# A change to a kernel

A Trainium2 kernel in Tile for eight cores. Each change is traced through the code before it is run; then its result is given, and at the end why.

## The inputs

From the reference program:

~~~python
kernel_name = 'mk_xattn_ffn_d1_seqx_r2_861f9f'
~~~

The reference program's inputs, by name, type and shape, before any split over the cores:

~~~text
x: bfloat16 [2, 2048, 512]
ctx_1024: bfloat16 [2, 77, 512]
L0_xattn_Wq: bfloat16 [512, 512]
L0_xattn_bq: bfloat16 [512]
L0_xattn_Wk: bfloat16 [512, 512]
L0_xattn_bk: bfloat16 [512]
L0_xattn_Wv: bfloat16 [512, 512]
L0_xattn_bv: bfloat16 [512]
L0_xattn_Wo: bfloat16 [512, 512]
L0_xattn_bo: bfloat16 [512]
L0_ffn_w_gate: bfloat16 [1408, 512]
L0_ffn_w_up: bfloat16 [1408, 512]
L0_ffn_w_down: bfloat16 [512, 1408]
~~~

## The kernel

This version passes the check below. Lines that stand in the diff are not repeated here, as marked.

~~~python
import numpy as np
import ml_dtypes
import concourse.bass as bass
from concourse import mybir
from concourse.libnrt import get_dma_mask_from_physical, logical_to_physical_core_id
BF = mybir.dt.bfloat16
F32 = mybir.dt.float32
F16 = mybir.dt.float16
U16 = mybir.dt.uint16
A = mybir.AluOpType
AF = mybir.ActivationFunctionType
X = mybir.AxisListType.X
_ALL = ("core_a", "core_b", "hbm")
GROUP = [list(range(8))]
P = 128
NT = 4
D = 512
S = 77
H = 16
# ... lines 20 to 25 stand in the diff
    return {
        "x": ("core_a", ("core_b", "hbm"), None),
        "ctx_1024": ("core_a", None, None),
        "L0_xattn_Wq": blk,
        "L0_xattn_Wk": blk,
        "L0_xattn_Wv": blk,
        "L0_xattn_Wo": blk,
        "L0_ffn_w_gate": rows,
        "L0_ffn_w_up": rows,
        "L0_ffn_w_down": rows,
    }
def kernel(tc, ins, outs):
    nc = tc.nc
    v, act, pe, pool = nc.vector, nc.scalar, nc.tensor, nc.gpsimd
    out = outs[0]
    x = ins["x"]
    cst_np = np.zeros((P, 128 + 4 * S + 32), np.float32)
    cst_np[:, 0:128] = np.eye(P)
    for g in range(4):
        for m in range(4):
            cst_np[32 * g + m, 128 + m * S:128 + (m + 1) * S] = -1.0
        cst_np[32 * g:32 * g + 32, 128 + 4 * S:] = np.eye(32)
    tri = np.where(np.arange(S)[None, :] > np.arange(P)[:, None], -1e30, 0.0)
    mask_np = np.zeros((8, P, 4, S), np.float32)
    for r in (0, 4):
        mask_np[r, :, 0, :] = tri
        for g in range(4):
            for c in range(3):
                mask_np[r, 32 * g:32 * g + 32, 1 + c, :] = tri[32 * c:32 * c + 32]
    cst_d = nc.inline_tensor(cst_np.astype(ml_dtypes.bfloat16), name="cst_c")
    mask_d = nc.inline_tensor(mask_np.reshape(8, P, 4 * S).astype(ml_dtypes.bfloat16), name="mask_c")
# ... lines 57 to 69 stand in the diff
        ident = cst[:, 0:128]
        negsel = cst[:, 128:128 + 4 * S].rearrange("p (m s) -> p m s", m=4)
        id32 = cst[:, 128 + 4 * S:]
        xt = cp.tile([P, NT, D], BF, name="xt")
        wa = cp.tile([P, 4, 256], BF, name="wa")
# ... lines 75 to 81 stand in the diff
        eps = cp.tile([P, 1], F32, name="eps")
# ... lines 83 to 112 stand in the diff
        pool.memset(vaug[:, :, 32:33], 1.0)
# ... lines 114 to 168 stand in the diff
            wall = wall_a[i // 2]
# ... lines 170 to 436 stand in the diff
~~~

## The check

Each version is built for the chip and then run in the instruction-level simulator with its race detector on. The run must end, and the outputs must be finite and agree with the reference within bounds. A version can fail by a data race, a semaphore race, a deadlock, NaN or inf, wrong values, a read of memory that it has not written, or a refusal by the build. The simulator fills memory that was never written with NaN and refuses most reads of bytes that still belong to an earlier tile. Tile gives a tile its slot at its first write; tiles of one tag take their slots in the order in which the code first writes them, while other ready work may be reordered; a deadlock over slots is found when the kernel is built.

## Change 1, to the kernel above

~~~diff
--- before.py
+++ after.py
@@ -20,6 +20,25 @@
 SB = 2.0 ** 14
 RND = 1.5 * 2.0 ** 32
 EPS = 1e-5
+LPOOL = ()
+HPOOL = ()
+ORDER = """
+ta0 ta1 bn0 tac0 bn1 ag0 bn2 sq0 ag1 rc0 bn3 sq1 ct ta2 xl0 ctc ag3 ta3 rc1 ag2 xt0 xl1 sq3 sq2 tac1 rc3 xt1
+rc2 xl3 xc0 xl2 xt3 wr0 xc1 xt2 xc3 K xc2 ex wr1 Q3 xb1 ws0 kc ws1 wi0 Q0 xb2 qc3 wi1 wm0 xb3 W wm1 qc0 wc1 wm2
+xb0 S3 vc Q2 wR0 mx32 wc0 mx30 Q1 qc2 wQ1 mx31 wm3 S0 qc1 wQ0 wR1 mx33 wQ2 S1 mx03 mx01 wt1 mx13 mx00 mt3 wt0
+wtc1 mx10 mx02 mc3 wtc0 mx12 E3 mx11 wQ3 S2 X31 X33 mx23 mt0 mx22 X32 mt1 mx20 X30 wd mx21 mc1 mc0 V30 wdc V31
+nr30 E1 nm30 nr31 nm31 mt2 X12 o3 mc2 X13 E2 oc3 X10 O3 X11 X21 X22 E0 X20 lb3 xr3 la3 X23 lv3 V10 lp3 X03 V11
+nr10 V20 X02 nm10 V21 ln3 nr11 X00 nr20 nm11 X01 nr21 nm20 o1 xn3 nm21 V00 V01 oc1 nr00 o2 La3 si O1 nm00 Lb3
+nr01 Lc3 nm01 oc2 Ld3 o0 Le3 xr1 O2 lb1 oc0 Lf3 la1 lv1 lp1 l3 xr2 lb2 O0 lc3 ln1 la2 lv2 xn1 lp2 G320 La1 xr0
+G300 lb0 sg32 Lb1 G311 ln2 la0 Lc1 sg30 lv0 Ld1 xn2 lp0 G301 Le1 Lf1 G331 ln0 gm30 xn0 La2 l1 G321 lc1 La0 G330
+Lb2 gm32 Lc2 G121 Lb0 sg33 Ld2 Lc0 G111 Le2 Ld0 G101 gm33 Le0 Ha31 G120 G131 Lf0 sg12 Hb31 Lf2 G100 Hc31 gm12
+G110 Hd31 sg10 He31 G130 gm10 sg11 Hf31 l0 sg13 l2 gm11 G310 lc0 gm13 lc2 Ha10 G031 sg31 Ha11 G200 G210 gm31
+sg20 Hb11 Hb10 Ha30 G230 sg21 G221 Hc10 sg23 Hb30 Hc11 G020 Hd10 Hd11 G201 He10 sg02 Hc30 G211 He11 Hd30 G001
+Hf11 gm21 G021 gm20 He30 G220 Ha20 G000 gm02 sg22 Hf30 G231 sg00 Hb20 gm22 h31 Hc20 gm23 h30 hc31 Hd20 G010
+Ha21 hc30 G030 sg01 gm00 D301 He20 sg03 Hb21 Hf10 G011 Hc21 Hf20 h11 gm01 h10 hc11 Hd21 h20 Ha00 D300 hc10 D310
+gm03 hc20 Hb00 He21 D10 Hc00 Ha01 Hf21 D20 Hd00 Hb01 yo30 Hc01 h21 He00 Hd01 D11 hc21 Hf00 He01 Hf01 h00 yo1
+D21 hc00 h01 yo2 D00 hc01 D01 D311 yo0 yo31
+"""
 def input_shard_spec():
     rows = (_ALL, None)
     blk = (("core_b", "hbm"), "core_a")
@@ -57,13 +76,10 @@
     from contextlib import ExitStack
     with ExitStack() as st:
         cp = st.enter_context(tc.sbuf_pool(name="const", bufs=1))
-        wk = st.enter_context(tc.sbuf_pool(name="work", bufs=2))
-        bank = st.enter_context(tc.psum_pool(name="bank", bufs=6))
-        mm = st.enter_context(tc.psum_pool(name="mm", bufs=2))
+        bank = st.enter_context(tc.psum_pool(name="bank", bufs=8))
         def bankt():
             return bank.tile([P, 512], F32, name="bankt")
-        def mmt():
-            return mm.tile([P, 512], F32, name="mmt")
+        mmt = bankt
         def trt():
             return bankt()[:].bitcast(BF)
         cst = cp.tile([P, 128 + 4 * S + 32], BF, name="cst")
@@ -75,7 +91,7 @@
         ctx = cp.tile([S, D], BF, name="ctx")
         bqk = cp.tile([8, 128], BF, name="bqk")
         bvb = cp.tile([S, D], BF, name="bvb")
-        bop = cp.tile([P, D], BF, name="bop")
+        bob = cp.tile([P, D], BF, name="bob")
         mask = cp.tile([P, 4, S], BF, name="mask")
         w = cp.tile([P, 2240], BF, name="w")
         gu = w[:, 0:1536].rearrange("p (g k) -> p g k", g=3)
@@ -83,30 +99,29 @@
         scr = cp.tile([P, 1], F32, name="scr")
         v.memset(eps[:], EPS)
         wg, wu, wd = ins["L0_ffn_w_gate"], ins["L0_ffn_w_up"], ins["L0_ffn_w_down"]
-        act.dma_start(out=cst[:], in_=cst_d[:, :])
-        for i, n in enumerate(("Wq", "Wk", "Wv", "Wo")):
-            nc.sync.dma_start(out=wa[:, i, :], in_=ins["L0_xattn_" + n][:, :])
-        for t in range(0, NT, 2):
-            act.dma_start(out=xt[:, t:t + 2, :], in_=x[0, t * P:(t + 2) * P, :].rearrange("(t p) d -> p t d", p=P))
+        act.dma_start(out=wa[:, 0, :], in_=ins["L0_xattn_Wq"][:, :])
         act.activation(scr[:], eps[:], AF.Sqrt)
+        nc.sync.dma_start(out=cst[:], in_=cst_d[:, :])
+        nc.sync.dma_start(out=wa[:, 1, :], in_=ins["L0_xattn_Wk"][:, :])
+        for t0, t1 in ((0, 1), (1, 2), (2, 4)):
+            nc.sync.dma_start(out=xt[:, t0:t1, :], in_=x[0, t0 * P:t1 * P, :].rearrange("(t p) d -> p t d", p=P))
+        nc.sync.dma_start(out=ctx[:], in_=ins["ctx_1024"][0])
+        for i, b in enumerate(("bq", "bk")):
+            nc.sync.dma_start(out=bqk[4 * i:4 * i + 4, :], in_=ins["L0_xattn_" + b][:].rearrange("(m p) -> m p", m=4))
+        nc.sync.dma_start(out=wa[:, 2, :], in_=ins["L0_xattn_Wv"][:, :])
+        nc.sync.dma_start(out=wa[:, 3, :], in_=ins["L0_xattn_Wo"][:, :])
         pool.memset(w[96:128, 1024:1536], 0.0)
-        pool.memset(bop[:], 0.0)
         nc.sync.dma_start(out=gu[:, 0, :], in_=wg[0:128, :])
         nc.sync.dma_start(out=gu[0:48, 1, :], in_=wg[128:176, :])
         nc.sync.dma_start(out=gu[48:128, 1, :], in_=wu[0:80, :])
         nc.sync.dma_start(out=gu[0:96, 2, :], in_=wu[80:176, :])
-        nc.sync.dma_start(out=ctx[:], in_=ins["ctx_1024"][0])
-        for i, b in enumerate(("bq", "bk")):
-            nc.sync.dma_start(out=bqk[4 * i:4 * i + 4, :], in_=ins["L0_xattn_" + b][:].rearrange("(m p) -> m p", m=4))
+        pid = nc.sync.partition_id()
+        nc.sync.dma_start(out=mask[:].rearrange("p c s -> p (c s)"),
+                          in_=mask_d[bass.ds(pid, 1), :, :].rearrange("o p s -> (o p) s"))
         nc.sync.dma_start(out=w[0:64, 1536:2240], in_=wd[:, 0:704])
         nc.sync.dma_start(out=w[64:128, 1536:2240], in_=wd[:, 704:1408])
         nc.sync.dma_start(out=bvb[:], in_=ins["L0_xattn_bv"][:].unsqueeze(0).broadcast_to([S, D]))
-        nc.sync.dma_start(out=bop[0:1, :], in_=ins["L0_xattn_bo"][:].unsqueeze(0))
-        pid = nc.sync.partition_id()
-        nc.sync.dma_start(out=mask[:].rearrange("p c s -> p (c s)"),
-                          in_=mask_d[bass.ds(pid, 1), :, :].rearrange("o p s -> (o p) s"))
-        ones = cp.tile([P, 128], BF, name="ones")
-        pool.memset(ones[:], 1.0)
+        nc.sync.dma_start(out=bob[:], in_=ins["L0_xattn_bo"][:].unsqueeze(0).broadcast_to([P, D]))
         mhalf = cp.tile([P, 1], F32, name="mhalf")
         pool.memset(mhalf[:], -0.5)
         vaug = cp.tile([S, H, 33], BF, name="vaug")
@@ -114,55 +129,41 @@
         mx = cp.tile([P, NT, 4, 32], BF, name="mx")
         pool.memset(mx[:], 0.0)
         eng = mybir.EngineType
-        slab_a = [cp.tile([P, 512], BF, name=f"slab_a{j}") for j in range(2)]
-        wall_a = [cp.tile([P, 8, 512], BF, name=f"wall_a{j}") for j in range(2)]
-        for j in range(2):
-            ps = trt()
-            for i in range(2):
-                for c in range(2):
-                    k = (i * 2 + c) * 128
-                    pe.transpose(ps[:, k:k + 128], wa[:, 2 * j + i, c * 128:(c + 1) * 128], ident)
-            act.copy(slab_a[j][:], ps[:, 0:512])
+        rot = st.enter_context(tc.sbuf_pool(name="rot", bufs=3))
+        st.enter_context(tc.manual_schedule(engines={eng.PE, eng.Activation, eng.DVE, eng.Pool}))
+        fns = {}
+        T = {}
+        def step(name):
+            def reg(f):
+                fns[name] = f
+                return f
+            return reg
         def gather(pairs):
             with tc.collective(replica_groups=GROUP, shared_outs=[d[:] for d, _ in pairs], sems=len(pairs)) as cc:
                 for (dst, src), recv in zip(pairs, cc.sems):
                     inc = cc.remote_dma_broadcast_einops(dst[:], src[:], remote_sem=recv, repeat="R p n -> S p R n")
                     cc.wait_inc(recv, inc, acquire=[dst[:]])
-        gather(list(zip(wall_a, slab_a)))
-        def ln_stats(src, mv):
-            st6 = wk.tile([P, 6], F32, name="st6")
-            v.bn_stats(st6[:], src)
-            v.bn_aggr(mv, st6[:])
-        xlnT = cp.tile([P, 4, D], BF, name="xlnT")
-        mv1 = cp.tile([P, NT, 2], F32, name="mv1")
-        sd1 = cp.tile([P, NT], F32, name="sd1")
-        rstd1 = cp.tile([P, NT], F32, name="rstd1")
-        xln = cp.tile([P, NT, D], BF, name="xln")
-        for t0 in range(0, NT, 2):
-            t1 = t0 + 2
-            for t in range(t0, t1):
-                ln_stats(xt[:, t, :], mv1[:, t, :])
-            act.activation(sd1[:, t0:t1], mv1[:, t0:t1, 1], AF.Sqrt, bias=eps[:])
-            v.reciprocal(rstd1[:, t0:t1], sd1[:, t0:t1])
-            for t in range(t0, t1):
-                v.tensor_scalar(xln[:, t, :], xt[:, t, :], mv1[:, t, 0:1], rstd1[:, t:t + 1], op0=A.subtract, op1=A.mult)
-        act.activation(scr[:], eps[:], AF.Exp)
-        for t in range(NT):
-            ps = trt()
-            for c in range(4):
-                pe.transpose(ps[:, c * 128:(c + 1) * 128], xln[:, t, c * 128:(c + 1) * 128], ident)
-            act.copy(xlnT[:, :, t * 128:(t + 1) * 128], ps[:, 0:512].rearrange("p (c n) -> p c n", c=4))
-        ctxT = cp.tile([P, 4, S], BF, name="ctxT")
-        bqkT = cp.tile([P, 8], F32, name="bqkT")
-        ps = trt()
-        for c in range(4):
-            pe.transpose(ps[:, c * 128:c * 128 + S], ctx[:, c * 128:(c + 1) * 128], ident[0:S, 0:S])
-        act.copy(ctxT[:], ps[:, 0:512].rearrange("p (c n) -> p c n", c=4)[:, :, 0:S])
-        ps = trt()
-        pe.transpose(ps[:, 0:8], bqk[:], ident[0:8, 0:8])
-        isq = float(1.0 / np.sqrt(32.0))
-        act.mul(bqkT[:, 0:4], ps[:, 0:4], isq)
-        act.copy(bqkT[:, 4:8], ps[:, 4:8])
+        def transposes(name, src, n=4):
+            T[name] = trt()
+            for c in range(n):
+                pe.transpose(T[name][:, c * 128:(c + 1) * 128], src[:, c * 128:(c + 1) * 128], ident)
+        def four(ap):
+            return ap[:, 0:512].rearrange("p (c n) -> p c n", c=4)
+        slab_a = [cp.tile([P, 512], BF, name=f"slab_a{j}") for j in range(2)]
+        wall_a = [cp.tile([P, 8, 512], BF, name=f"wall_a{j}") for j in range(2)]
+        @step("ta")
+        def _(i):
+            if i % 2 == 0:
+                T["ta", i // 2] = trt()
+            for c in range(2):
+                k = (i % 2 * 2 + c) * 128
+                pe.transpose(T["ta", i // 2][:, k:k + 128], wa[:, i, c * 128:(c + 1) * 128], ident)
+        @step("tac")
+        def _(j):
+            act.copy(slab_a[j][:], T["ta", j][:, 0:512])
+            T["tac", j] = True
+            if ("tac", 1 - j) in T:
+                gather(list(zip(wall_a, slab_a)))
         def wslice(i, kc, m=None):
             k = (i % 2 * 2 + kc % 2) * 128
             a = kc // 2 * 4
@@ -170,267 +171,297 @@
             if m is None:
                 return wall[:, a:a + 4, k:k + 128]
             return wall[:, a + m, k:k + 128]
+        xlnT = cp.tile([P, 4, D], BF, name="xlnT")
+        st1 = cp.tile([P, NT, 6], F32, name="st1")
+        mv1 = cp.tile([P, NT, 2], F32, name="mv1")
+        sd1 = cp.tile([P, NT], F32, name="sd1")
+        rstd1 = cp.tile([P, NT], F32, name="rstd1")
+        xln = cp.tile([P, NT, D], BF, name="xln")
+        step("bn")(lambda t: v.bn_stats(st1[:, t, :], xt[:, t, :]))
+        step("ag")(lambda t: v.bn_aggr(mv1[:, t, :], st1[:, t, :]))
+        step("sq")(lambda t: act.activation(sd1[:, t:t + 1], mv1[:, t, 1:2], AF.Sqrt, bias=eps[:]))
+        step("rc")(lambda t: v.reciprocal(rstd1[:, t:t + 1], sd1[:, t:t + 1]))
+        step("xl")(lambda t: v.tensor_scalar(xln[:, t, :], xt[:, t, :], mv1[:, t, 0:1], rstd1[:, t:t + 1], op0=A.subtract, op1=A.mult))
+        step("xt")(lambda t: transposes(("x", t), xln[:, t]))
+        step("xc")(lambda t: act.copy(xlnT[:, :, t * 128:(t + 1) * 128], four(T["x", t])))
+        ctxT = cp.tile([P, 4, S], BF, name="ctxT")
+        bqkT = cp.tile([P, 8], F32, name="bqkT")
+        isq = float(1.0 / np.sqrt(32.0))
+        @step("ct")
+        def _():
+            T["c"] = trt()
+            for c in range(4):
+                pe.transpose(T["c"][:, c * 128:c * 128 + S], ctx[:, c * 128:(c + 1) * 128], ident[0:S, 0:S])
+            pe.transpose(T["c"][:, 512:520], bqk[:], ident[0:8, 0:8])
+        @step("ctc")
+        def _():
+            act.copy(ctxT[:], four(T["c"])[:, :, 0:S])
+            act.copy(bqkT[:], T["c"][:, 512:520])
+        step("ex")(lambda: act.activation(scr[:], eps[:], AF.Exp))
+        step("si")(lambda: act.activation(scr[:], eps[:], AF.Silu))
         kT = cp.tile([P, 4, S], BF, name="kT")
         qT = cp.tile([P, 4, D], BF, name="qT")
-        def k_proj():
-            ps = mmt()
+        @step("K")
+        def _():
+            ps = T["K"] = mmt()
             for m in range(4):
                 for kc in range(4):
                     pe.matmul(ps[:, m * 128:m * 128 + S], wslice(1, kc, m), ctxT[:, kc, :], start=(kc == 0), stop=(kc == 3))
-            v.tensor_tensor(kT[:], ps[:].rearrange("p (m s) -> p m s", m=4)[:, :, 0:S],
-                            bqkT[:, 4:8].unsqueeze(2).broadcast_to([P, 4, S]), A.add)
-        def q_proj(m):
-            ps = mmt()
-            for kc in range(4):
-                pe.matmul(ps[:], wslice(0, kc, m), xlnT[:, kc, :], start=(kc == 0), stop=(kc == 3))
-            act.activation(qT[:, m, :], ps[:], AF.Identity, bias=bqkT[:, m:m + 1], scale=isq)
-        def v_proj():
-            ps = mmt()
+        step("kc")(lambda: v.tensor_tensor(kT[:], T["K"][:].rearrange("p (m s) -> p m s", m=4)[:, :, 0:S],
+                                           bqkT[:, 4:8].unsqueeze(2).broadcast_to([P, 4, S]), A.add))
+        @step("Q")
+        def _(t):
+            ps = T["Q", t] = mmt()
+            for m in range(4):
+                for kc in range(4):
+                    pe.matmul(ps[:, m * 128:(m + 1) * 128], wslice(0, kc, m), xlnT[:, kc, t * 128:(t + 1) * 128], start=(kc == 0), stop=(kc == 3))
+        @step("qc")
+        def _(t):
+            for m in range(4):
+                act.activation(qT[:, m, t * 128:(t + 1) * 128], T["Q", t][:, m * 128:(m + 1) * 128], AF.Identity, bias=bqkT[:, m:m + 1])
+        @step("W")
+        def _():
+            ps = T["W"] = mmt()
             for kc in range(4):
                 pe.matmul(ps[0:S, :], ctxT[:, kc, :], wslice(2, kc), start=(kc == 0), stop=(kc == 3))
-            v.tensor_tensor(vaug[:, :, 0:32], ps[0:S, :].rearrange("p (h d) -> p h d", h=H),
-                            bvb[:].rearrange("p (h d) -> p h d", h=H), A.add)
-        mT = cp.tile([P, D], BF, name="mT")
-        pT = [cp.tile([S, 4, 4, 128], BF, name=f"pT{t}") for t in range(NT)]
-        yout = cp.tile([P, NT, D], BF, name="yout")
-        rbuf = cp.tile([P, NT, 8, D], BF, name="rbuf")
-        x2b = cp.tile([P, NT, D], BF, name="x2b")
-        xqT = cp.tile([P, NT, 4, 128], BF, name="xqT")
-        ao_t, mv_t, h_t = {}, {}, {}
-        def stage_S(t):
-            tok = slice(t * 128, (t + 1) * 128)
-            ps = [bankt() for _ in range(4)]
-            if t == 0:
-                for g in range(4):
-                    pe.matmul(ps[g][:, 0:4 * S], ident, mask[:, 0].unsqueeze(1).broadcast_to([P, 4, S]), start=True, stop=False)
-            for m in range(4):
-                for g in range(4):
-                    r = slice(32 * g, 32 * g + 32)
-                    pe.matmul(ps[g][:, m * S:(m + 1) * S], qT[r, m, tok], kT[r, m, :], start=(t > 0), stop=(t > 0 or m == 3))
-            for g in range(4):
-                v.tensor_reduce(mx[:, t, g, 0:4], ps[g][:, 0:4 * S].rearrange("p (m s) -> p m s", m=4), axis=X, op=A.max)
-        def stage_s(t):
-            tok = slice(t * 128, (t + 1) * 128)
-            pt = trt()
-            pe.transpose(pt[:, 0:128], mx[:, t].rearrange("p g c -> p (g c)"), ident)
-            act.copy(mT[:, tok], pt[:, 0:128])
-        def stage_E(t):
-            tok = slice(t * 128, (t + 1) * 128)
-            rs = [slice(32 * g, 32 * g + 32) for g in range(4)]
-            ps = [bankt() for _ in range(4)]
-            for m in range(4):
-                c0 = m * 128
-                for g in range(4):
-                    pe.matmul(ps[g][0:S, c0:c0 + 128], kT[rs[g], m, :], qT[rs[g], m, tok], start=True, stop=False)
-                for g in range(4):
-                    pe.matmul(ps[g][0:S, c0:c0 + 128], negsel[rs[g], m, :], mT[rs[g], tok], start=False, stop=(t > 0))
-                if t == 0:
-                    for c in range(3):
-                        for g in range(4):
-                            pe.matmul(ps[g][0:S, c0 + 32 * c:c0 + 32 * c + 32], mask[rs[g], 1 + c, :], id32[rs[g], :],
-                                      start=False, stop=(c == 2))
-            for g in range(4):
-                act.activation(pT[t][:, g], ps[g][0:S, :].rearrange("p (m n) -> p m n", m=4), AF.Exp)
-        def stage_V(t):
-            ao = wk.tile([P, D], BF, name="ao")
-            for i in range(2):
-                ps = bankt()
-                for k in range(8):
-                    h = 8 * i + k
-                    pe.matmul(ps[:, k * 33:k * 33 + 33], pT[t][:, h % 4, h // 4, :], vaug[:, h, :], start=True, stop=True)
-                av = ps[:, 0:264].rearrange("p (h e) -> p h e", h=8)
-                rs = wk.tile([P, 8], F32, name="rs")
-                v.reciprocal(rs[:], av[:, :, 32])
-                v.tensor_tensor(ao[:, i * 256:(i + 1) * 256].rearrange("p (h d) -> p h d", h=8), av[:, :, 0:32],
-                                rs[:].unsqueeze(2).broadcast_to([P, 8, 32]), A.mult)
-            ao_t[t] = ao
-        def stage_o(t):
-            ao = ao_t[t]
-            pt = trt()
-            for c in range(4):
-                pe.transpose(pt[:, c * 128:(c + 1) * 128], ao[:, c * 128:(c + 1) * 128], ident)
-            aoT = wk.tile([P, 4, 128], BF, name="aoT")
-            act.copy(aoT[:], pt[:, 0:512].rearrange("p (c n) -> p c n", c=4))
-            ao_t[t] = aoT
-        def stage_O(t):
-            aoT = ao_t[t]
-            ps = mmt()
-            pe.matmul(ps[:], ident, xt[:, t, :], start=True, stop=False)
-            pe.matmul(ps[:], ones[:], bop[:], start=False, stop=False)
-            for kc in range(4):
-                pe.matmul(ps[:], aoT[:, kc, :], wslice(3, kc), start=False, stop=(kc == 3))
-            mv = wk.tile([P, 2], F32, name="mv2")
-            ln_stats(ps[:], mv[:])
-            ve = wk.tile([P, 1], F32, name="ve2")
-            rstd = wk.tile([P, 1], F32, name="rstd2")
-            nmr = wk.tile([P, 1], F32, name="nmr2")
-            v.tensor_scalar(ve[:], mv[:, 1:2], EPS, None, op0=A.add)
-            pool.tensor_tensor(rstd[:], ve[:], mhalf[:], A.pow)
-            v.scalar_tensor_tensor(nmr[:], mv[:, 0:1], -1.0, rstd[:], A.mult, A.mult)
-            xn = wk.tile([P, D], BF, name="xn")
-            act.activation(xn[:].rearrange("p (j b) -> p b j", j=16), ps[:].rearrange("p (b j) -> p b j", j=16),
-                           AF.Identity, bias=nmr[:], scale=rstd[:])
-            act.copy(x2b[:, t, :], ps[:])
-            mv_t[t] = xn
-        def quant(src, nrm, b, tag):
-            n = nrm * 16 * b
-            pj = "p (r j b) -> p r j b"
-            am = wk.tile([P, nrm * b], F32, name="am" + tag)
-            v.tensor_reduce(am[:].rearrange("p (r b) -> p r b", r=nrm),
-                            src.rearrange("p (r j b) -> p r b j", r=nrm, j=16), axis=X, op=A.max, apply_absolute_value=True)
-            sc = wk.tile([P, nrm * b], BF, name="sc" + tag)
-            inv = wk.tile([P, nrm * b], BF, name="inv" + tag)
-            v.tensor_scalar(sc[:], am[:], SB / 6.0, 1e-12 * SB, op0=A.mult, op1=A.max)
-            with nc.allow_low_precision(reason="block scale kept in bf16"):
-                v.reciprocal(inv[:], sc[:])
-            y = wk.tile([P, n], F16, name="y" + tag)
-            bc = lambda z: z[:].rearrange("p (r b) -> p r b", r=nrm).unsqueeze(2).broadcast_to([P, nrm, 16, b])
-            v.tensor_tensor(y[:].rearrange(pj, r=nrm, j=16), src.rearrange(pj, r=nrm, j=16), bc(inv), A.mult)
-            v.tensor_scalar(y[:].bitcast(U16), y[:].bitcast(U16), RND, -RND, op0=A.add, op1=A.add)
-            q = wk.tile([P, n], BF, name="q" + tag)
-            v.tensor_tensor(q[:].rearrange(pj, r=nrm, j=16), y[:].rearrange(pj, r=nrm, j=16), bc(sc), A.mult)
-            return q
-        def stage_L(t):
-            mv_t[t] = quant(mv_t[t][:], 1, 32, "x")
-        def stage_l(t):
-            xq = mv_t[t]
-            pt = trt()
-            for c in range(4):
-                pe.transpose(pt[:, c * 128:(c + 1) * 128], xq[:, c * 128:(c + 1) * 128], ident)
-            act.copy(xqT[:, t], pt[:, 0:512].rearrange("p (c n) -> p c n", c=4))
-        def stage_G(t, rp):
-            if rp == 0:
-                h_t[t] = [wk.tile([P, 704], BF, name=f"h{i}") for i in range(2)]
-            h = h_t[t][rp // 2]
-            pg, pu = bankt(), bankt()
-            for u, ps in enumerate((pg, pu)):
-                for kc in range(4):
-                    pe.matmul(ps[:, 0:352], xqT[:, t, kc, :],
-                              wall_g[:, 2 * rp:2 * rp + 2, kc * 352 + u * 176:kc * 352 + (u + 1) * 176],
-                              start=(kc == 0), stop=(kc == 3))
-            sg = wk.tile([P, 352], BF, name="sg")
-            act.activation(sg[:], pg[:, 0:352], AF.Silu)
-            b0 = (rp % 2) * 22
-            dst = h[:].rearrange("p (j b) -> p j b", j=16)[:, :, b0:b0 + 22].rearrange("p j b -> p b j")
-            v.tensor_tensor(dst, pu[:, 0:352].rearrange("p (b j) -> p b j", j=16),
-                            sg[:].rearrange("p (b j) -> p b j", j=16), A.mult)
-        hq_t, hT_t = {}, {}
-        def stage_H(t, i):
-            hq_t[t, i] = quant(h_t[t][i][:], 1, 44, "h")
-        def stage_h(t, i):
-            if i == 0:
-                hT_t[t] = [wk.tile([P, 5, 128], BF, name="hTa"), wk.tile([P, 6, 128], BF, name="hTb")]
-            hT = hT_t[t][i]
-            q = hq_t[t, i]
-            pt = trt()
-            if i == 0:
-                for c in range(5):
-                    pe.transpose(pt[:, c * 128:(c + 1) * 128], q[:, c * 128:(c + 1) * 128], ident)
-                act.copy(hT[:], pt[:, 0:640].rearrange("p (c n) -> p c n", n=128))
-            else:
-                q0 = hq_t[t, 0]
-                pe.transpose(pt[0:64, 0:128], q0[:, 640:704], ident)
-                pe.transpose(pt[64:128, 0:128], q[:, 0:64], ident)
-                for c in range(5):
-                    pe.transpose(pt[:, (c + 1) * 128:(c + 2) * 128], q[:, 64 + c * 128:64 + (c + 1) * 128], ident)
-                act.copy(hT[:], pt[:, 0:768].rearrange("p (c n) -> p c n", n=128))
-        dps = {}
-        def stage_D(t, i):
-            hT = hT_t[t][i]
-            if i == 0:
-                dps[t] = mmt()
-                pe.matmul(dps[t][:], ident, x2b[:, t, :], start=True, stop=False)
-            ps = dps[t]
-            n = 6 if i else 5
-            for c in range(n):
-                k = (5 * i + c) * 64
-                pe.matmul(ps[:], hT[:, c, :], wall_d[:, :, k:k + 64], start=False, stop=(i == 1 and c == n - 1))
-            if i:
-                act.copy(yout[:, t, :], ps[:])
-                send(t)
-        def send(t):
-            o = out.rearrange("a (r t p) d -> t p (a r) d", r=4, p=P)[t]
-            for arm in tc.SwitchCoreId([mybir.EngineType.Pool, mybir.EngineType.SP], n=128):
-                r = arm.logical % 8
-                base = arm.logical - r
-                tgt = logical_to_physical_core_id(base)
-                if r:
-                    cc.remote_dma(rbuf[:, t, r, :], yout[:, t, :], remote_sem=cc.sems[t], pid=tgt % 8,
-                                  routing_id=arm.pa.rid, dma_engine_mask=get_dma_mask_from_physical(int(arm) % 128, tgt))
-                else:
-                    tot = sum(get_dma_mask_from_physical(logical_to_physical_core_id(base + k), tgt).bit_count() for k in range(1, 8))
-                    cc.wait_entry_barrier(synchronizes=[rbuf[:]])
-                    cc.wait_inc(cc.sems[t], tot, acquire=[rbuf[:, t]])
-                    nc.sync.dma_start(out=o[:, 0], in_=yout[:, t, :])
-                    nc.sync.dma_start(out=o[:, 1:8], in_=rbuf[:, t, 1:8, :])
+        step("vc")(lambda: v.tensor_tensor(vaug[:, :, 0:32], T["W"][0:S, :].rearrange("p (h d) -> p h d", h=H),
+                                           bvb[:].rearrange("p (h d) -> p h d", h=H), A.add))
         nb = 140
         wam = cp.tile([P, nb], F32, name="wam")
         wsc = cp.tile([P, nb], BF, name="wsc")
         wsf = cp.tile([P, nb], F32, name="wsf")
         winv = cp.tile([P, nb], F32, name="winv")
         wy = cp.tile([P, 2240], F16, name="wy")
-        wq = cp.tile([P, 2240], BF, name="wq")
-        def wquant(b0, b1, groups):
-            c0, c1 = b0 * 16, b1 * 16
-            v.tensor_reduce(wam[:, b0:b1], w[:, c0:c1].rearrange("p (b j) -> p b j", j=16), axis=X, op=A.max,
-                            apply_absolute_value=True)
-            v.tensor_scalar(wsf[:, b0:b1], wam[:, b0:b1], SB / 6.0, 1e-12 * SB, op0=A.mult, op1=A.max)
-            v.tensor_copy(wsc[:, b0:b1], wsf[:, b0:b1])
-            v.reciprocal(winv[:, b0:b1], wsf[:, b0:b1])
-            for g0, n in groups:
-                e = slice(g0 * 16, (g0 + n) * 16)
-                v.tensor_tensor(wy[:, e].rearrange("p (j b) -> p b j", j=16), w[:, e].rearrange("p (b j) -> p b j", j=16),
-                                winv[:, g0:g0 + n].unsqueeze(2).broadcast_to([P, n, 16]), A.mult)
-            v.tensor_scalar(wy[:, c0:c1].bitcast(U16), wy[:, c0:c1].bitcast(U16), RND, -RND, op0=A.add, op1=A.add)
-            for g0, n in groups:
-                e = slice(g0 * 16, (g0 + n) * 16)
-                v.tensor_tensor(wq[:, e].rearrange("p (j b) -> p j b", j=16), wy[:, e].rearrange("p (j b) -> p j b", j=16),
-                                wsc[:, g0:g0 + n].unsqueeze(1).broadcast_to([P, 16, n]), A.mult)
+        wq = w
+        part = (slice(0, 96), slice(96, 140))
+        pcol = (slice(0, 1536), slice(1536, 2240))
+        grp = ((0, 32), (32, 32), (64, 32), (96, 44))
+        step("wr")(lambda j: v.tensor_reduce(wam[:, part[j]], w[:, pcol[j]].rearrange("p (b j) -> p b j", j=16), axis=X, op=A.max,
+                                             apply_absolute_value=True))
+        step("ws")(lambda j: v.tensor_scalar(wsf[:, part[j]], wam[:, part[j]], SB / 6.0, 1e-12 * SB, op0=A.mult, op1=A.max))
+        step("wc")(lambda j: v.tensor_copy(wsc[:, part[j]], wsf[:, part[j]]))
+        step("wi")(lambda j: v.reciprocal(winv[:, part[j]], wsf[:, part[j]]))
+        step("wR")(lambda j: v.tensor_scalar(wy[:, pcol[j]].bitcast(U16), wy[:, pcol[j]].bitcast(U16), RND, -RND, op0=A.add, op1=A.add))
+        @step("wm")
+        def _(g):
+            g0, n = grp[g]
+            e = slice(g0 * 16, (g0 + n) * 16)
+            v.tensor_tensor(wy[:, e].rearrange("p (j b) -> p b j", j=16), w[:, e].rearrange("p (b j) -> p b j", j=16),
+                            winv[:, g0:g0 + n].unsqueeze(2).broadcast_to([P, n, 16]), A.mult)
+        @step("wQ")
+        def _(g):
+            g0, n = grp[g]
+            e = slice(g0 * 16, (g0 + n) * 16)
+            v.tensor_tensor(wq[:, e].rearrange("p (j b) -> p j b", j=16), wy[:, e].rearrange("p (j b) -> p j b", j=16),
+                            wsc[:, g0:g0 + n].unsqueeze(1).broadcast_to([P, 16, n]), A.mult)
         slab_g = cp.tile([P, 1408], BF, name="slab_g")
         wall_g = cp.tile([P, 8, 1408], BF, name="wall_g")
         slab_d = cp.tile([P, 704], BF, name="slab_d")
         wall_d = cp.tile([P, 8, 704], BF, name="wall_d")
-        def w_gu():
-            for cpair in range(2):
-                ps = trt()
-                for ci in range(2):
-                    c = cpair * 2 + ci
-                    for g in range(3):
-                        n = 128 if g < 2 else 96
-                        pe.transpose(ps[:, ci * 352 + g * 128: ci * 352 + g * 128 + n],
-                                     wq[0:n, g * 512 + c * 128: g * 512 + (c + 1) * 128], ident[0:n, 0:n])
-                act.copy(slab_g[:, cpair * 704:(cpair + 1) * 704], ps[:, 0:704])
-            gather([(wall_g, slab_g)])
-        def w_dn():
+        @step("wt")
+        def _(cpair):
+            ps = T["wt", cpair] = trt()
+            for ci in range(2):
+                c = cpair * 2 + ci
+                for g in range(3):
+                    n = 128 if g < 2 else 96
+                    pe.transpose(ps[:, ci * 352 + g * 128: ci * 352 + g * 128 + n],
+                                 wq[0:n, g * 512 + c * 128: g * 512 + (c + 1) * 128], ident[0:n, 0:n])
+        @step("wtc")
+        def _(cpair):
+            act.copy(slab_g[:, cpair * 704:(cpair + 1) * 704], T["wt", cpair][:, 0:704])
+            T["wtc", cpair] = True
+            if ("wtc", 1 - cpair) in T:
+                gather([(wall_g, slab_g)])
+        @step("wd")
+        def _():
             wdq = wq[:, 1536:2240]
             ps, pt = trt(), trt()
+            T["wd"] = ps, pt
             for c in range(5):
                 pe.transpose(ps[:, c * 64:(c + 1) * 64], wdq[0:64, c * 128:(c + 1) * 128], ident[0:64, 0:64])
             pe.transpose(ps[0:64, 320:384], wdq[0:64, 640:704], ident[0:64, 0:64])
             pe.transpose(pt[64:128, 0:64], wdq[64:128, 0:64], ident[64:128, 64:128])
             for c in range(5):
                 pe.transpose(pt[:, (1 + c) * 64:(2 + c) * 64], wdq[64:128, 64 + c * 128:64 + (c + 1) * 128], ident[64:128, 64:128])
+        @step("wdc")
+        def _():
+            ps, pt = T["wd"]
             act.copy(slab_d[:, 0:320], ps[:, 0:320])
             act.copy(slab_d[0:64, 320:384], ps[0:64, 320:384])
             act.copy(slab_d[64:128, 320:384], pt[64:128, 0:64])
             act.copy(slab_d[:, 384:704], pt[:, 64:384])
             gather([(wall_d, slab_d)])
-        wquant(0, 96, ((0, 32), (32, 32), (64, 32)))
-        k_proj()
-        q_proj(0)
-        q_proj(1)
-        w_gu()
-        q_proj(2)
-        wquant(96, 140, ((96, 44),))
-        q_proj(3)
-        v_proj()
-        w_dn()
-        coll = tc.collective(replica_groups=GROUP, shared_outs=[rbuf[:]], sems=NT)
-        cc = st.enter_context(coll)
-        stages = dict(S=stage_S, s=stage_s, E=stage_E, V=stage_V, o=stage_o, O=stage_O, L=stage_L, l=stage_l,
-                      G=stage_G, H=stage_H, h=stage_h, D=stage_D)
-        order = """S0 s0 S1 E0 s1 V0 S2 E1 o0 s2 V1 O0 S3 E2 o1 L0 s3 V2 O1 E3 l0 o2 L1 G00 V3 O2 G01 l1 L2 o3 G02 O3 H00 G03 l2 L3 G10 h00 H01 G11 l3 D00 G12 h01 H10 G13 D01 G20 h10 H11 G21 D10 h11 G22 H20 D11 G23 h20 H21 G30 D20 G31 h21 H30 G32 D21 G33 h30 D30 H31 h31 D31"""
-        for step in order.split():
-            stages[step[0]](*[int(c) for c in step[1:]])
-            if step == "E3":
-                act.activation(scr[:], eps[:], AF.Silu)
+        mT = cp.tile([P, D], BF, name="mT")
+        pT = [cp.tile([S, 4, 4, 128], BF, name=f"pT{t}") for t in range(NT)]
+        rbuf = cp.tile([P, NT, 8, D], BF, name="rbuf")
+        x2b = cp.tile([P, NT, D], BF, name="x2b")
+        xqT = cp.tile([P, NT, 4, 128], BF, name="xqT")
+        tok = [slice(t * 128, (t + 1) * 128) for t in range(NT)]
+        rg = [slice(32 * g, 32 * g + 32) for g in range(4)]
+        def sb(shape, dt, name, t):
+            small = int(np.prod(shape[1:])) < 200
+            T[name, t] = cp.tile(shape, dt, name=f"{name}_{t}") if small else rot.tile(shape, dt, name=name)
+            return T[name, t]
+        @step("S")
+        def _(t):
+            ps = [bankt() for _ in range(4)]
+            for g in range(4):
+                T["S", t, g] = ps[g]
+            if t == 0:
+                for g in range(4):
+                    pe.matmul(ps[g][:, 0:4 * S], ident, mask[:, 0].unsqueeze(1).broadcast_to([P, 4, S]), start=True, stop=False)
+            for m in range(4):
+                for g in range(4):
+                    pe.matmul(ps[g][:, m * S:(m + 1) * S], qT[rg[g], m, tok[t]], kT[rg[g], m, :], start=(t > 0), stop=(t > 0 or m == 3))
+        step("mx")(lambda t, g: v.tensor_reduce(mx[:, t, g, 0:4], T["S", t, g][:, 0:4 * S].rearrange("p (m s) -> p m s", m=4),
+                                                axis=X, op=A.max))
+        step("mt")(lambda t: transposes(("m", t), mx[:, t].rearrange("p g c -> p (g c)"), 1))
+        step("mc")(lambda t: act.copy(mT[:, tok[t]], T["m", t][:, 0:128]))
+        @step("E")
+        def _(t):
+            ps = [bankt() for _ in range(4)]
+            for g in range(4):
+                T["E", t, g] = ps[g]
+            for m in range(4):
+                c0 = m * 128
+                for g in range(4):
+                    pe.matmul(ps[g][0:S, c0:c0 + 128], kT[rg[g], m, :], qT[rg[g], m, tok[t]], start=True, stop=False)
+                for g in range(4):
+                    pe.matmul(ps[g][0:S, c0:c0 + 128], negsel[rg[g], m, :], mT[rg[g], tok[t]], start=False, stop=(t > 0))
+                if t == 0:
+                    for c in range(3):
+                        for g in range(4):
+                            pe.matmul(ps[g][0:S, c0 + 32 * c:c0 + 32 * c + 32], mask[rg[g], 1 + c, :], id32[rg[g], :],
+                                      start=False, stop=(c == 2))
+        step("X")(lambda t, g: act.activation(pT[t][:, g], T["E", t, g][0:S, :].rearrange("p (m n) -> p m n", m=4), AF.Exp, scale=isq))
+        @step("V")
+        def _(t, i):
+            if i == 0:
+                sb([P, D], BF, "ao", t)
+                sb([P, H], F32, "rs", t)
+            ps = T["V", t, i] = bankt()
+            for k in range(8):
+                h = 8 * i + k
+                pe.matmul(ps[:, k * 33:k * 33 + 33], pT[t][:, h % 4, h // 4, :], vaug[:, h, :], start=True, stop=True)
+        def av(t, i):
+            return T["V", t, i][:, 0:264].rearrange("p (h e) -> p h e", h=8)
+        step("nr")(lambda t, i: v.reciprocal(T["rs", t][:, 8 * i:8 * i + 8], av(t, i)[:, :, 32]))
+        step("nm")(lambda t, i: v.tensor_tensor(T["ao", t][:, i * 256:(i + 1) * 256].rearrange("p (h d) -> p h d", h=8), av(t, i)[:, :, 0:32],
+                                                T["rs", t][:, 8 * i:8 * i + 8].unsqueeze(2).broadcast_to([P, 8, 32]), A.mult))
+        step("o")(lambda t: transposes(("o", t), T["ao", t]))
+        step("oc")(lambda t: act.copy(sb([P, 4, 128], BF, "aoT", t)[:], four(T["o", t])))
+        xb = cp.tile([P, NT, D], BF, name="xb")
+        step("xb")(lambda t: pool.tensor_tensor(xb[:, t, :], xt[:, t, :], bob[:], A.add))
+        @step("O")
+        def _(t):
+            ps = T["O", t] = mmt()
+            pe.matmul(ps[:], ident, xb[:, t, :], start=True, stop=False)
+            for kc in range(4):
+                pe.matmul(ps[:], T["aoT", t][:, kc, :], wslice(3, kc), start=False, stop=(kc == 3))
+        step("lb")(lambda t: v.bn_stats(sb([P, 6], F32, "st2", t)[:], T["O", t][:]))
+        step("la")(lambda t: v.bn_aggr(sb([P, 2], F32, "mv2", t)[:], T["st2", t][:]))
+        step("lv")(lambda t: v.tensor_scalar(sb([P, 1], F32, "ve", t)[:], T["mv2", t][:, 1:2], EPS, None, op0=A.add))
+        step("lp")(lambda t: pool.tensor_tensor(sb([P, 1], F32, "rstd2", t)[:], T["ve", t][:], mhalf[:], A.pow))
+        step("ln")(lambda t: v.scalar_tensor_tensor(sb([P, 1], F32, "nmr", t)[:], T["mv2", t][:, 0:1], -1.0, T["rstd2", t][:], A.mult, A.mult))
+        step("xn")(lambda t: act.activation(sb([P, D], BF, "xn", t)[:].rearrange("p (j b) -> p b j", j=16),
+                                            T["O", t][:].rearrange("p (b j) -> p b j", j=16),
+                                            AF.Identity, bias=T["nmr", t][:], scale=T["rstd2", t][:]))
+        step("xr")(lambda t: act.copy(x2b[:, t, :], T["O", t][:]))
+        def jb(ap):
+            return ap.rearrange("p (j b) -> p j b", j=16)
+        def bc(ap, b):
+            return ap.unsqueeze(1).broadcast_to([P, 16, b])
+        def q_steps(pref, b, src, on_pool):
+            def q0(*k):
+                v.tensor_reduce(sb([P, b], F32, pref + "am", k)[:], src(*k)[:].rearrange("p (j b) -> p b j", j=16), axis=X, op=A.max,
+                                apply_absolute_value=True)
+            def q1(*k):
+                v.tensor_scalar(sb([P, b], BF, pref + "sc", k)[:], T[pref + "am", k][:], SB / 6.0, 1e-12 * SB, op0=A.mult, op1=A.max)
+            def q2(*k):
+                with nc.allow_low_precision(reason="block scale kept in bf16"):
+                    v.reciprocal(sb([P, b], BF, pref + "iv", k)[:], T[pref + "sc", k][:])
+            def q3(*k):
+                v.tensor_tensor(jb(sb([P, 16 * b], F16, pref + "y", k)[:]), jb(src(*k)[:]), bc(T[pref + "iv", k][:], b), A.mult)
+            def q4(*k):
+                y = T[pref + "y", k][:].bitcast(U16)
+                v.tensor_scalar(y, y, RND, -RND, op0=A.add, op1=A.add)
+            def q5(*k):
+                e = pool if k[0] in on_pool else v
+                e.tensor_tensor(jb(sb([P, 16 * b], BF, pref + "q", k)[:]), jb(T[pref + "y", k][:]), bc(T[pref + "sc", k][:], b), A.mult)
+            for n, f in enumerate((q0, q1, q2, q3, q4, q5)):
+                step(f"{pref}{'abcdef'[n]}")(f)
+        q_steps("L", 32, lambda t: T["xn", t], LPOOL)
+        step("l")(lambda t: transposes(("l", t), T["Lq", (t,)]))
+        step("lc")(lambda t: act.copy(xqT[:, t], four(T["l", t])))
+        @step("G")
+        def _(t, rp, u):
+            if rp % 2 == 0 and u == 0:
+                sb([P, 704], BF, "h", (t, rp // 2))
+            ps = T["G", t, rp, u] = bankt()
+            for kc in range(4):
+                pe.matmul(ps[:, 0:352], xqT[:, t, kc, :],
+                          wall_g[:, 2 * rp:2 * rp + 2, kc * 352 + u * 176:kc * 352 + (u + 1) * 176],
+                          start=(kc == 0), stop=(kc == 3))
+        step("sg")(lambda t, rp: act.activation(sb([P, 352], BF, "sg", (t, rp))[:], T["G", t, rp, 0][:, 0:352], AF.Silu))
+        @step("gm")
+        def _(t, rp):
+            b0 = (rp % 2) * 22
+            dst = jb(T["h", (t, rp // 2)][:])[:, :, b0:b0 + 22].rearrange("p j b -> p b j")
+            v.tensor_tensor(dst, T["G", t, rp, 1][:, 0:352].rearrange("p (b j) -> p b j", j=16),
+                            T["sg", (t, rp)][:].rearrange("p (b j) -> p b j", j=16), A.mult)
+        q_steps("H", 44, lambda t, i: T["h", (t, i)], HPOOL)
+        @step("h")
+        def _(t, i):
+            q = T["Hq", (t, i)]
+            pt = T["ht", t, i] = trt()
+            if i == 0:
+                for c in range(5):
+                    pe.transpose(pt[:, c * 128:(c + 1) * 128], q[:, c * 128:(c + 1) * 128], ident)
+            else:
+                pe.transpose(pt[0:64, 0:128], T["Hq", (t, 0)][:, 640:704], ident)
+                pe.transpose(pt[64:128, 0:128], q[:, 0:64], ident)
+                for c in range(5):
+                    pe.transpose(pt[:, (c + 1) * 128:(c + 2) * 128], q[:, 64 + c * 128:64 + (c + 1) * 128], ident)
+        step("hc")(lambda t, i: act.copy(sb([P, 6, 128], BF, "hT", (t, i))[:, 0:5 + i],
+                                         T["ht", t, i][:, 0:640 + 128 * i].rearrange("p (c n) -> p c n", n=128)))
+        @step("D")
+        def _(t, i, c=None):
+            cols = slice(0, D) if c is None else slice(c * 256, c * 256 + 256)
+            nblk = slice(0, 8) if c is None else slice(4 * c, 4 * c + 4)
+            if i == 0:
+                T["D", t, c] = mmt()
+            ps = T["D", t, c][:, 0:cols.stop - cols.start]
+            for b in range(5 + i):
+                k = (5 * i + b) * 64
+                pe.matmul(ps, T["hT", (t, i)][:, b, :], wall_d[:, nblk, k:k + 64], start=(i == 0 and b == 0), stop=(i == 1 and b == 5))
+        @step("yo")
+        def _(t, c=None):
+            cols = slice(0, D) if c is None else slice(c * 256, c * 256 + 256)
+            y = cp.tile([P, cols.stop - cols.start], BF, name=f"y{t}_{c}")
+            v.tensor_tensor(y[:], T["D", t, c][:, 0:cols.stop - cols.start], x2b[:, t, cols], A.add)
+            send(t, c or 0, cols, y)
+        coll = tc.collective(replica_groups=GROUP, shared_outs=[rbuf[:]], sems=NT + 1)
+        cc_out = []
+        def send(t, k, cols, y):
+            if not cc_out:
+                cc_out.append(st.enter_context(coll))
+            cc = cc_out[0]
+            sem = cc.sems[t + k]
+            o = out.rearrange("a (r t p) d -> t p (a r) d", r=4, p=P)[t]
+            for arm in tc.SwitchCoreId([eng.Pool, eng.SP], n=128):
+                r = arm.logical % 8
+                base = arm.logical - r
+                tgt = logical_to_physical_core_id(base)
+                if r:
+                    cc.remote_dma(rbuf[:, t, r, cols], y[:], remote_sem=sem, pid=tgt % 8,
+                                  routing_id=arm.pa.rid, dma_engine_mask=get_dma_mask_from_physical(int(arm) % 128, tgt))
+                else:
+                    tot = sum(get_dma_mask_from_physical(logical_to_physical_core_id(base + j), tgt).bit_count() for j in range(1, 8))
+                    cc.wait_entry_barrier(synchronizes=[rbuf[:]])
+                    cc.wait_inc(sem, tot, acquire=[rbuf[:, t, :, cols]])
+                    nc.sync.dma_start(out=o[:, 0, cols], in_=y[:])
+                    nc.sync.dma_start(out=o[:, 1:8, cols], in_=rbuf[:, t, 1:8, cols])
+        for item in ORDER.split():
+            name = item.rstrip("0123456789")
+            fns[name](*[int(c) for c in item[len(name):]])
~~~

### Trace

1. The diff, hunk by hunk.
 - Hunk 1 adds `LPOOL`, `HPOOL` (both empty) and the step list `ORDER`.
 - Hunk 2 merges the PSUM pools `bank` (6) and `mm` (2) into one tag `bankt` with 8 bufs.
 - Hunk 3 replaces `bop` by `bob`, [P, 512].
 - Hunk 4 reorders the input DMAs and drops `ones`.
 - Hunk 5 adds the pool `rot` (3 bufs), `manual_schedule` for four engines and the `step` registry; LayerNorm 1 becomes steps.
 - Hunk 6 turns every stage into a step, moves `isq` from Q into Exp, makes `wq = w`, puts `x + bo` on Pool, splits token tile 3's down projection by columns, and enters the output collective lazily with `sems=NT + 1`.

2. Banks: are more than 8 `bankt` tiles live at some point of `ORDER`? Counted by the last reader:
 - `S3` brings 5 (W, four S); `vc` gives 4, `Q2` 5, `mx32 mx30` 3, `Q1` 4, `qc2` 3, `mx31` 2.
 - `S0` makes 6, `qc1` and `mx33` 4, `S1` 8: exactly full. Then `mx03 mx01` 6, `wt1` 7, `mx13 mx00` 5, `mt3 wt0` 7, down to 1 after `mx12`.
 - `E3` and `mx11` give 4, `S2` 8, full again. `X31 X33 mx23` 5, and `wd` later peaks at 5.
 - `E1` 6, `E2` 7, `E0` 7, `V20` 7. The G and H section stays at 6 or fewer; the D tail at 5 or fewer.

 Slots come from a free pool, so 8 suffices even with the long-lived `G031`.

3. `rot`, 3 slots per tag. `ao`, `aoT`, `xn`, `Ly`, `Lq` have four tiles each; the fourth write follows the first tile's last read (for example `l3` precedes `Lf0`, `Ld3` precedes `xn0`). For `h`: written by `gm30`, `gm32`, `gm12`, then `gm10`; `Hd31`, last reader of h(3,1), stands before `gm10`. Later h(0,0) at `gm00` follows `Hd20`. `Hy` peaks at 3 (`Hd10 Hd11 Hd30`), and `Hq` at 3.

4. `sg`: at `sg02` the tiles of `sg20`, `sg21`, `sg23` are all live, since `gm21` stands later. Is this a cycle? `sg02` on ScalarE needs the slot freed by `gm21` on VectorE. Before `gm21`, VectorE runs `Hc30 He11 Hd30 Hf11`; `gm21` needs `sg21` (earlier on ScalarE) and `G211` on PE. `G211` needs `xqT` from `lc2` and a bank; holding `G020` unread leaves 5 live banks. Nothing before `gm21` needs ScalarE work after `sg02`, so the wait is met. The manual schedule holds the list order per engine only; how the engines interleave is left to the scheduler.

5. `hT`: `hc31`, `hc30`, `hc11`, then `hc10` after `D300`, which frees hT(3,0). Now 31, 11, 10 are held, and hT(3,1) lives until `D311` near the end. `hc20` needs a slot, while `D10`, the last reader of hT(1,0), stands after it. `D10` reads `hc10`'s result and `wall_d`, needs one bank of a nearly empty pool, and PE's preceding `D310` reads hT(3,1). Neither depends on `hc20`. After `D10` the copy proceeds; `D20` and `D11` precede `hc21`, `D21` precedes `hc00`, and `D00` precedes `hc01`. No cycle.

6. Names and producers: does every step find its `T` key? `ta0` and `ta2` allocate; `tac1` finds `("tac", 0)` and gathers both walls. `G320` and `G300` create the two h tiles of tile 3 before `gm32` and `gm30`; `G120`, `G100`, `G200`, `G020`, `G220`, `G000` do so before their `gm`. `D301` parses as t=3, i=0, c=1, and `D311` reads that same key. `yo30` follows `D310`; `yo31` follows `D311`.

7. In-place `wq = w`: could `wQ` destroy bytes still needed? `wr0` and `wr1` read both parts early; `wm0 wm1 wm2` precede `wR0`, which precedes `wQ1 wQ0 wQ2`; `wm3` precedes `wR1`, then `wQ3`. Each `wQ(g)` writes only its own columns after `wm(g)` read them. `wt1` follows `wQ2` and `wd` follows `wQ3`. Tile's dependencies carry the order.

8. Scale: `qc` now adds an unscaled bias, `ctc` copies `bqkT` unscaled from columns 512:520 (byte 1024 to 1040, inside the 2 KiB bank), and `X` uses `scale=isq` on scores minus maximum. exp(isq·(s−max)) equals the former value. The mask becomes about −1.8e29 after scaling, so exp gives 0.

9. PSUM flags. The Trainium skill's PSUM page says a first matmul clears the bank's bits, not its data. `Q` runs its four column groups one after another, each closed before the next. `S0` keeps one start per bank with the mask and then accumulates. `D301` and `D300` use separate banks. `O` starts with `xb`, and D no longer carries the residual; `yo` adds `x2b` on VectorE, with one PSUM input.

10. Engine legality: `xb` and `lp` on Pool read SBUF only; `bob` is broadcast by a DMA whose source repeats. `xb` is rounded to bf16, a small error beside the bf16 `x2b`.

11. Output collective: sems t+k are 3, 1, 2, 0 and 4 for `yo30`, `yo1`, `yo2`, `yo0`, `yo31`; five distinct, matching `NT + 1`. Each remote write lands in its own `rbuf[:, t, r, cols]`, and the waits acquire the same columns before the store.

12. Space: walls 49.5 KiB, `rbuf` 32, `rot` 3 × 11584 B = 33.9, and the remaining tiles near 80 give about 196 KiB against about 208. Margin exceeds 5 KiB.

13. Weighing. The riskiest new accesses are the `sg02` and `hc20` first writes, each needing a slot freed by a step listed later. They close through `gm21` and `D10`, which depend on neither. The remaining doubt is how the manual schedule treats such a wait, which no printed line decides. The forecast is a pass.

Verdict before the run: it passes the check (chance of passing: 73 in 100).

### Result

The version passed the check.

## Why change 1 passed

A near version read memory that it had not written, or went out of bounds:

~~~text
concourse.bass_interp.WorkerFailure: Worker process crashed during simulation: 1 (exit code 1), 5 (exit code 1)
Worker 1 raised RuntimeError: Attempt to read data for sbuf tensor slab_g_166 (id: 39) accessed memory that's partially uninitialized
(The other workers' errors are in this exception's `raised`, and on stderr.)
~~~

From that version to this one:

~~~diff
--- before.py
+++ after.py
@@ -162,5 +162,6 @@
         def _(j):
             act.copy(slab_a[j][:], T["ta", j][:, 0:512])
-            if j:
+            T["tac", j] = True
+            if ("tac", 1 - j) in T:
                 gather(list(zip(wall_a, slab_a)))
         def wslice(i, kc, m=None):
@@ -270,5 +271,6 @@
         def _(cpair):
             act.copy(slab_g[:, cpair * 704:(cpair + 1) * 704], T["wt", cpair][:, 0:704])
-            if cpair:
+            T["wtc", cpair] = True
+            if ("wtc", 1 - cpair) in T:
                 gather([(wall_g, slab_g)])
         @step("wd")
~~~

The most fragile place is the gather of the gate and up slab. `ORDER` lists `wtc1` before `wtc0`. Step `wtc1` copies `slab_g[:, 704:1408]`, and `wtc0` copies `slab_g[:, 0:704]`. The broadcast in `gather([(wall_g, slab_g)])` reads all 1408 columns.

In the near version `if cpair:` fired the gather inside `wtc1`, when the code had not yet issued the copy of columns 0 to 703. Tile can order a read only after writes already issued, so the broadcast read bytes that no one had written. The message fits: `sbuf tensor slab_g_166` is "partially uninitialized", which is half of the slab.

The passing version sets `T["wtc", cpair] = True` and gathers on `if ("wtc", 1 - cpair) in T:`. On `wtc1` the key `("wtc", 0)` is absent; on `wtc0` the key `("wtc", 1)` is present, so the gather is issued once, after both copies. The kernel before the change was protected by the `for cpair in range(2):` loop in `w_gu`, with the gather after it.

The deciding rule, that a read of unwritten memory is an error, comes from the check and the message; the order comes from the code. The slot waits at `sg02` and `hc20` did not deadlock the build.

On a chip. No chip run of this version is shown, and a pass in the simulator leaves that open.

The trace in hindsight. The forecast was right, but the `wtc` line that separates this version from the near one was not examined. Step 6 checks producers by `T` key and never mentions `wtc`; step 7 names `wt1` and `wd` but no `wtc`, so the reversed pair `wtc1`, `wtc0` went untested. Step 13 calls `sg02` and `hc20` "the riskiest new accesses"; the near version's run shows a riskier one in the read of `slab_g`.

Step 12 is false in "walls 49.5 KiB": 16384 + 22528 + 11264 = 50176 B, which is 49.0 KiB. The margin conclusion stands.

Step 3 picks a wrong example in `Lf0`: `Lq` is written by `Lf3`, `Lf1`, `Lf0`, `Lf2`, so the fourth write is `Lf2`; `l3` precedes that too, and the conclusion stands.

The bank recount in step 2 (peak 8) and the other slot recounts in steps 3 to 5 hold. The pass settles step 13's doubt about how the manual schedule treats a slot wait, for this order.

To carry over. When a loop is split into steps that a list may order freely, check that an action meant for the end, such as a gather of the whole slab, is triggered by both parts being written and not by a fixed index.
